# A change to a kernel

A Trainium2 kernel in raw Bass. Each change is traced through the code before it is run; then its result is given, and at the end why.

## The inputs

From the reference program:

~~~python
kernel_name = 'mk_dlrm_tower_d1_rec_r8_6da897'
~~~

The reference program's inputs, by name, type and shape:

~~~text
dense_ctx: float32 [2048, 16]
ids: int32 [2048, 39]
tbl_0: float32 [125000, 16]
tbl_1: float32 [125000, 16]
tbl_2: float32 [1250, 16]
tbl_3: float32 [125000, 16]
tbl_4: float32 [1000, 16]
tbl_5: float32 [1250, 16]
tbl_6: float32 [12500, 16]
tbl_7: float32 [1000, 16]
tbl_8: float32 [1000, 16]
tbl_9: float32 [125000, 16]
tbl_10: float32 [1250, 16]
tbl_11: float32 [1250, 16]
tbl_12: float32 [12500, 16]
tbl_13: float32 [1000, 16]
tbl_14: float32 [12500, 16]
tbl_15: float32 [1000, 16]
tbl_16: float32 [125000, 16]
tbl_17: float32 [125000, 16]
tbl_18: float32 [12500, 16]
tbl_19: float32 [12500, 16]
tbl_20: float32 [125000, 16]
tbl_21: float32 [1000, 16]
tbl_22: float32 [12500, 16]
tbl_23: float32 [12500, 16]
tbl_24: float32 [125000, 16]
tbl_25: float32 [12500, 16]
tbl_26: float32 [12500, 16]
tbl_27: float32 [12500, 16]
tbl_28: float32 [1250, 16]
tbl_29: float32 [12500, 16]
tbl_30: float32 [1000, 16]
tbl_31: float32 [1250, 16]
tbl_32: float32 [12500, 16]
tbl_33: float32 [1250, 16]
tbl_34: float32 [1000, 16]
tbl_35: float32 [12500, 16]
tbl_36: float32 [1000, 16]
tbl_37: float32 [1000, 16]
tbl_38: float32 [125000, 16]
W_top1: float32 [272, 512]
b_top1: float32 [512]
W_top2: float32 [512, 256]
b_top2: float32 [256]
W_top3: float32 [256, 1]
L0_rec_w0: float32 [39, 39, 128]
L0_rec_w1: float32 [39, 64, 128]
L0_rec_w2: float32 [39, 64, 128]
L0_rec_b0: float32 [128]
L0_rec_b1: float32 [128]
L0_rec_b2: float32 [128]
~~~

## The kernel

This version passes the check below. Lines that stand in the diff are not repeated here, as marked.

~~~python
from contextlib import ExitStack
import concourse.bass as bass
from concourse import mybir
P = 128
B = 2048
F = 39
D = 16
S = 128
HALF = S // 2
BT = B // P
LANES = 4
Q = D // LANES
CHUNK = LANES * P
CHUNKS = BT * Q
PARTS = 3
ROT = 3
ROWS0 = ROT * F
ROTATIONS = list(range(1, (F + 1) // 2)) + [0]
T0 = -(-len(ROTATIONS) // ROT)
T1 = (F + 1) // 2
# ... lines 21 to 28 stand in the diff
M1 = H1 // P
M2 = H2 // P
NB = 512
VOCAB = [125000, 125000, 1250, 125000, 1000, 1250, 12500, 1000, 1000, 125000, 1250, 1250, 12500, 1000, 12500,
         1000, 125000, 125000, 12500, 12500, 125000, 1000, 12500, 12500, 125000, 12500, 12500, 12500, 1250,
         12500, 1000, 1250, 12500, 1250, 1000, 12500, 1000, 1000, 125000]
ALU = mybir.AluOpType
ACT = mybir.ActivationFunctionType
# ... lines 37 to 47 stand in the diff
        def ps(name, shape, dt=F32):
# ... lines 49 to 108 stand in the diff
        s_h1r = sem("s_h1r")
        s_h2 = sem("s_h2")
        s_h2r = sem("s_h2r")
# ... lines 112 to 187 stand in the diff
                    pool.tensor_tensor(lanesum[:, :, :], r[:, :, 0:half], r[:, :, half:], ALU.add) \
                        .then_inc(s_add, 1)
                    pool.wait_ge(s_add, done + 1)
                else:
                    pool.tensor_tensor(lanesum[:, :, :], lanesum[:, :, :], r[:, :, 0:half], ALU.add) \
                        .then_inc(s_add, 1)
                    pool.wait_ge(s_add, done + 1)
                    pool.tensor_tensor(lanesum[:, :, :], lanesum[:, :, :], r[:, :, half:], ALU.add) \
                        .then_inc(s_add, 1)
                    pool.wait_ge(s_add, done + 2)
                pool.sem_inc(s_sum, 1)
# ... lines 199 to 273 stand in the diff
                act.wait_ge(s_xt, n + 1)
                wait_past(act, s_sel, I0 * n)
                nc.scalar.activation(x0parts[:, :], ps_xt[0:PARTS * F, :], ACT.Copy).then_inc(s_x0, 1)
            def stack_copy(n, made):
# ... lines 278 to 310 stand in the diff
            for q in range(Q):
                step(0, q)
# ... lines 313 to 327 stand in the diff
                    if m == 0:
                        wait_past(act, s_y, n)
                    nc.scalar.activation(hidden[:, M1 + m, :], z[:, :], ACT.Relu,
                                         bias=bt2_sb[:, m:m + 1]).then_inc(s_h2r, 1)
                act.wait_ge(s_y, n + 1)
                nc.scalar.activation(y_sb[0:1, bass.ds(NB * n, NB)], ps_z2[0:1, :], ACT.Copy).then_inc(s_yc, 1)
            mlp(0)
            with act.Fori(1, B // NB) as n:
                mlp(n)
        @block.tensor
        def _(pe):
            def transposes(n, q):
                wait_past(pe, s_x0, n)
                for d in range(LANES):
# ... lines 342 to 419 stand in the diff
                    for k in range(M1):
                        pe.wait_ge(s_h1r, M1 * n + k + 1)
                        last = nc.tensor.matmul(z[:, :], wt2_sb[:, k, P * m:P * (m + 1)], hidden[:, k, :],
                                                start=k == 0, stop=k == M1 - 1)
                    last.then_inc(s_h2, 1)
                wait_past(pe, s_yc, n)
                for k in range(M2):
                    pe.wait_ge(s_h2r, M2 * n + k + 1)
                    last = nc.tensor.matmul(ps_z2[0:1, :], wt3_sb[:, k:k + 1], hidden[:, M1 + k, :],
                                            start=k == 0, stop=k == M2 - 1)
                last.then_inc(s_y, 1)
            mlp(0)
            with pe.Fori(1, B // NB) as n:
                mlp(n)
def kernel(**inputs):
    import ml_dtypes
    import numpy as np
    import concourse.bacc as bacc
    from concourse.bass_utils import run_bass_kernel_spmd as run
    f32 = np.float32
    x = {k: np.asarray(v) for k, v in inputs.items()}
    w0 = x["L0_rec_w0"]
    w0a, w0b = np.zeros((P, T0, S), f32), np.zeros((P, T0, S), f32)
    sel = np.zeros((PARTS * F, 2 * I0, P), ml_dtypes.bfloat16)
    h = np.arange(F)
    rows = [part * F for part in range(PARTS)]
    for i in range(ROT):
        for r0 in rows:
            sel[r0 + h, 0, i * F + h] = 1
    for n, r in enumerate(ROTATIONS):
        t, i = divmod(n, ROT)
        k = (h + r) % F
        w0a[i * F + h, t] = w0[h, k]
        if r:
            w0b[i * F + h, t] = w0[k, h]
        for r0 in rows:
            sel[r0 + k, 1 + t, i * F + h] = 1
    def pairs(w):
        full = np.zeros((2 * T1, HALF, S), f32)
        full[:F] = w
        return np.ascontiguousarray(full.reshape(T1, P, S).transpose(1, 0, 2))
    swap = np.r_[HALF:S, 0:HALF]
    cin_bias = np.stack([x["L0_rec_b0"], x["L0_rec_b1"][swap], x["L0_rec_b2"]], axis=1)
    wt1 = x["W_top1"][np.r_[swap, S:S + S + DENSE]]
    arrays = {
        "ids": np.ascontiguousarray(x["ids"].reshape(BT, P, F)),
        "dense_t": np.ascontiguousarray(x["dense_ctx"].T),
        "sel": sel,
        "ident": np.eye(P, dtype=ml_dtypes.bfloat16),
        "w0a": w0a,
        "w0b": w0b,
        "w1": pairs(x["L0_rec_w1"][:, :, swap]),
        "w2": pairs(x["L0_rec_w2"]),
        "cin_bias": np.ascontiguousarray(cin_bias),
        "wt1": np.ascontiguousarray(wt1),
        "bt1": np.ascontiguousarray(x["b_top1"].reshape(M1, P).T),
        "wt2": x["W_top2"],
        "bt2": np.ascontiguousarray(x["b_top2"].reshape(M2, P).T),
        "wt3": np.ascontiguousarray(x["W_top3"].reshape(M2, P).T),
    }
    tables = {f"tbl_{f}": x[f"tbl_{f}"] for f in range(F)}
    nc = bacc.Bacc("TRN2", target_bir_lowering=False, num_devices=1)
    def dram(name, a):
        return nc.dram_tensor(name, a.shape, mybir.dt.from_np(a.dtype), kind="ExternalInput").ap()
    tbl_aps = [dram(f"tbl_{f}", tables[f"tbl_{f}"]) for f in range(F)]
    aps = {name: dram(name, a) for name, a in arrays.items()}
    out = nc.dram_tensor("out", (B, 1), F32, kind="ExternalOutput").ap()
    x0rows = nc.dram_tensor("x0rows", (2, 2 * T1, CHUNK), F32, kind="Internal").ap()
    dlrm_tower(nc, tbl_aps, x0rows=x0rows, out=out, **aps)
    arrays.update(tables)
    r = run(nc, [arrays], core_ids=[0])
    return r.results[0]["out"]
~~~

## The check

Each version is built for the chip and then run in the instruction-level simulator with its race detector on. The run must end, and the outputs must be finite and agree with the reference within bounds. A version can fail by a data race, a semaphore race, a deadlock, NaN or inf, wrong values, a read of memory that it has not written, or a refusal by the build. The simulator fills memory that was never written with NaN and refuses most reads of bytes that still belong to an earlier tile.

## Change 1, to the kernel above

~~~diff
--- before.py
+++ after.py
@@ -21,8 +21,12 @@
 I0 = (T0 + 1) // 2
 I1 = T1 // 2
 TWICE = 4
-ITEMS = I0 + 2 * I1
-RING = 6
+PRODS = 6
+SPLITS = 6
+SPLIT_PLACE = 7
+SELECT_PLACE = 5
+STACK_PLACE = 9
+LAG = 3
 H1 = 512
 H2 = 256
 DENSE = 16
@@ -37,11 +41,31 @@
 F32 = mybir.dt.float32
 BF16 = mybir.dt.bfloat16
 I32 = mybir.dt.int32
-assert I0 % 2 == 0 and I1 % 2 == 0 and ITEMS % RING == 0 and Q % 2 == 0
+F32R = mybir.dt.float32r
+WHOLE, V, G = "whole", "V", "G"
+KINDS1 = [G, V, G, V, G, V, G, V, G]
+KINDS2 = [G, V, G, G, V, G, G, V, G]
+LAYER1 = [(1, j, kind) for j, kind in enumerate([WHOLE] + KINDS1)]
+LAYER0 = [(0, j, WHOLE) for j in range(I0)]
+LAYER2 = [(2, j, kind) for j, kind in enumerate([WHOLE] + KINDS2)]
+ITEMS = LAYER1 + LAYER0 + LAYER2
+LAST_ITEMS = LAYER1 + LAYER2
+def count(items, kinds):
+    return sum(kind in kinds for _, _, kind in items)
+NI = len(ITEMS)
+NS = count(ITEMS, (V, G))
+NV = count(ITEMS, (V,))
+NG = count(ITEMS, (G,))
+SPLIT_AT = [k for k, (_, _, kind) in enumerate(ITEMS) if kind != WHOLE]
+SW = 2 * (I1 - 1)
+assert I0 % 2 == 0 and Q % 2 == 0 and NI % PRODS == 0 and NS % SPLITS == 0
 def wait_past(eng, sem, value):
     if not isinstance(value, int) or value > 0:
         eng.wait_ge(sem, value)
-def dlrm_tower(nc, tables, ids, dense_t, sel, ident, w0a, w0b, w1, w2, cin_bias, wt1, bt1, wt2, bt2, wt3, x0rows, out):
+def first_item(c):
+    return I0 + NI * c
+def dlrm_tower(nc, tables, ids, dense_t, sel, ident, w0a, w0b, w1, w2, cin_bias, wt1, bt1, wt2, bt2, wt3,
+               x0rows, out):
     with ExitStack() as ctx:
         def sb(name, shape, dt=F32):
             return ctx.enter_context(nc.sbuf_tensor(name, shape, dt))
@@ -49,60 +73,75 @@
             return ctx.enter_context(nc.psum_tensor(name, shape, dt))
         def sem(name):
             return ctx.enter_context(nc.semaphore(name))
-        sel_sb = sb("sel_sb", [PARTS * F, 2 * I0, P], BF16)
+        sel_buf = sb("sel_buf", [P, I0 * P])
         ident_sb = sb("ident_sb", [P, P], BF16)
-        w0a_sb = sb("w0a_sb", [P, T0, S])
-        w0b_sb = sb("w0b_sb", [P, T0, S])
         w0_sb = sb("w0_sb", [P, T0, S])
-        w1_sb = sb("w1_sb", [P, T1, S])
-        w2_sb = sb("w2_sb", [P, T1, S])
+        w1_sb = sb("w1_sb", [P, 2, S])
+        w2_sb = sb("w2_sb", [P, 2, S])
+        w_hi = sb("w_hi", [P, 2, SW, S], F32R)
+        w_lo = sb("w_lo", [P, 2, SW, S], F32R)
         cb_sb = sb("cb_sb", [P, 3])
-        wt1_sb = sb("wt1_sb", [P, 2, H1])
-        wt1d_sb = sb("wt1d_sb", [DENSE, H1])
-        dense_sb = sb("dense_sb", [DENSE, B])
-        wt2_sb = sb("wt2_sb", [P, M1, H2])
         wt3_sb = sb("wt3_sb", [P, M2])
         bt1_sb = sb("bt1_sb", [P, M1])
         bt2_sb = sb("bt2_sb", [P, M2])
         ids_sb = sb("ids_sb", [P, F], I32)
         emb = sb("emb", [P, F, D])
-        rem = sb("rem", [P, F, D])
-        rem2 = sb("rem2", [P, F, D])
         parts = sb("parts", [P, D, PARTS * F], BF16)
         x0parts = sb("x0parts", [PARTS * F, CHUNK], BF16)
         x0stack = sb("x0stack", [P, CHUNK])
-        x0rep = sb("x0rep", [P, I1 + TWICE, 2, CHUNK])
-        hidden = x0rep[:, 0:I1, :, :].rearrange("p a b n -> p (a b) n")
-        maps1 = sb("maps1", [P, CHUNK])
-        maps2 = sb("maps2", [P, CHUNK])
-        prod = sb("prod", [P, RING, 2, CHUNK])
+        x0rep = sb("x0rep", [P, TWICE + I1, 2, CHUNK])
+        prod = sb("prod", [P, PRODS, 2, CHUNK])
+        hi = sb("hi", [P, SPLITS, 2, CHUNK], F32R)
+        lo = sb("lo", [P, SPLITS, 2, CHUNK], F32R)
         direct = sb("direct", [P, 2, 2, CHUNK])
         lanesum = sb("lanesum", [P, 2, CHUNK // 2])
         logit = sb("logit", [P, 2, B])
-        y_sb = sb("y_sb", [1, B])
-        ps_sel = ps("ps_sel", [P, 2, 2, CHUNK])
+        ps_sel = ps("ps_sel", [P, 2, CHUNK])
+        maps1 = ps("maps1", [P, CHUNK])
+        maps2 = ps("maps2", [P, CHUNK])
         ps_z0 = ps("ps_z0", [P, CHUNK])
         ps_z1 = ps("ps_z1", [P, CHUNK])
         ps_z2 = ps("ps_z2", [P, CHUNK])
         ps_xt = ps("ps_xt", [P, CHUNK], BF16)
+        sel_sb = sel_buf[0:PARTS * F, :].bitcast(BF16).rearrange("p (g m) -> p g m", m=P)
+        stage0 = prod[:, 0:2, :, :].rearrange("p a b n -> p (a b n)")[:, 0:2 * T0 * S] \
+            .rearrange("p (a g m) -> p a g m", a=2, m=S)
+        stage = x0rep[:, 0:5, :, :].rearrange("p a b n -> p (a b n)")[:, 0:2 * SW * S] \
+            .rearrange("p (a g m) -> p a g m", a=2, m=S)
+        once = x0rep[:, 0:TWICE, :, :].rearrange("p a b n -> p (a b n)")
+        dense_sb = once[0:DENSE, 0:B]
+        wt1_sb = once[:, B:B + 2 * H1].rearrange("p (k m) -> p k m", k=2)
+        wt2_sb = once[:, B + 2 * H1:B + 2 * H1 + M1 * H2].rearrange("p (k m) -> p k m", k=M1)
+        wt1d_sb = sel_buf[0:DENSE, 0:H1]
+        hidden = x0rep[:, TWICE:2 * TWICE, :, :].rearrange("p a b n -> p (a b) n")
+        y_sb = direct[0:1, :, :, :].rearrange("p a b n -> p (a b n)")
+        ps_h1 = (ps_sel[:, 0, :], ps_sel[:, 1, :], maps1[:, :], maps2[:, :])
+        s_ids = sem("s_ids")
         s_cin_w = sem("s_cin_w")
+        s_mlp_c = sem("s_mlp_c")
         s_mlp_w = sem("s_mlp_w")
-        s_ids = sem("s_ids")
+        s_store = sem("s_store")
+        s_rep = [sem(f"s_rep{j}") for j in range(I1)]
         s_gather = sem("s_gather")
         s_w0 = sem("s_w0")
+        s_whi = sem("s_whi")
+        s_wlo = sem("s_wlo")
         s_step = sem("s_step")
         s_split = sem("s_split")
         s_xt = sem("s_xt")
         s_x0 = sem("s_x0")
         s_sel = sem("s_sel")
         s_stack = sem("s_stack")
-        s_store = sem("s_store")
-        s_rep = [sem(f"s_rep{j}") for j in range(I1)]
         s_prod = sem("s_prod")
+        s_hi = sem("s_hi")
+        s_lov = sem("s_lov")
+        s_log = sem("s_log")
         s_used = sem("s_used")
-        s_relu0 = sem("s_relu0")
-        s_relu1 = sem("s_relu1")
-        s_relu2 = sem("s_relu2")
+        s_maps1 = sem("s_maps1")
+        s_maps2 = sem("s_maps2")
+        s_direct0 = sem("s_direct0")
+        s_direct1 = sem("s_direct1")
+        s_direct2 = sem("s_direct2")
         s_add = sem("s_add")
         s_sum = sem("s_sum")
         s_h1 = sem("s_h1")
@@ -112,76 +151,102 @@
         s_y = sem("s_y")
         s_yc = sem("s_yc")
         s_out = sem("s_out")
-        CIN_LOADS = 7
-        MLP_LOADS = 7
+        CIN_LOADS = 9
         ADDS = 2 * Q
         block = ctx.enter_context(nc.Block())
-        def base(c):
-            return I0 + ITEMS * c
         def pair(parity, j):
-            return x0rep[:, I1 + j if parity and j < TWICE else j, :, :]
+            return x0rep[:, j if parity and j < TWICE else TWICE + j, :, :]
+        def wait_lo(eng, kind, c, items, k):
+            if kind == V:
+                eng.wait_ge(s_lov, NV * c + count(items[:k + 1], (V,)))
+            else:
+                eng.wait_ge(s_log, NG * c + count(items[:k + 1], (G,)))
+        def wait_split_free(eng, c, items, k):
+            before = count(items[:k], (V, G)) - SPLITS
+            if before >= 0:
+                at = [i for i, (_, _, kind) in enumerate(items) if kind != WHOLE][before]
+                eng.wait_ge(s_used, first_item(c) + at + 1)
+            elif not isinstance(c, int) or c > 0:
+                eng.wait_ge(s_used, first_item(c - 1) + SPLIT_AT[before + NS] + 1)
+        def split_slot(items, k):
+            return count(items[:k], (V, G)) % SPLITS
+        def make_lo(eng, op, c, items, k, done):
+            slot = split_slot(items, k)
+            eng.wait_ge(s_hi, NS * c + count(items[:k + 1], (V, G)))
+            wait_split_free(eng, c, items, k)
+            op(lo[:, slot, :, :], prod[:, (I0 + k) % PRODS, :, :], hi[:, slot, :, :].bitcast(F32),
+               ALU.subtract).then_inc(done, 1)
         @block.sync
         def _(sp):
             def replicate(n, parity):
                 sp.wait_ge(s_stack, n + 1)
                 sp.nop(nofuse=True)
                 if not isinstance(n, int) or n > 1:
-                    sp.wait_ge(s_prod, base(n - 1))
+                    sp.wait_ge(s_prod, first_item(n - 1))
                     sp.nop(nofuse=True)
                 sp.dma_start(x0rows[parity], x0stack[0:2 * T1, :]).then_inc(s_store, 16)
                 sp.wait_ge(s_store, 16 * (n + 1))
                 sp.nop(nofuse=True)
                 for j in range(I1):
                     if not isinstance(n, int) or n > 0:
-                        sp.wait_ge(s_prod, base(n - 1) + j + 1 + (0 if j < TWICE else I1 + I0))
+                        sp.wait_ge(s_prod, first_item(n - 1) + j + 1 + (0 if j < TWICE else I1 + I0))
                         sp.nop(nofuse=True)
                     for i in range(2):
                         rows = x0rows[parity, 4 * j + i:4 * j + i + 3:2, :]
                         sp.dma_start(pair(parity, j)[HALF * i:HALF * (i + 1), :, :],
                                      rows[None, :, :].broadcast_to([HALF, 2, CHUNK])).then_inc(s_rep[j], 16)
-            def next_ids(t):
-                sp.wait_ge(s_gather, 16 * F * (t + 1))
+            def load_ids(t):
+                sp.wait_ge(s_gather, 16 * F * t)
                 sp.nop(nofuse=True)
-                sp.dma_start(ids_sb[:, :], ids[bass.ds(t + 1, 1), :, :].rearrange("o p f -> (o p) f")) \
+                sp.dma_start(ids_sb[:, :], ids[bass.ds(t, 1), :, :].rearrange("o p f -> (o p) f")) \
                     .then_inc(s_ids, 16)
+            def step(t, q):
+                replicate(Q * t + q + 1, (q + 1) % 2)
             sp.dma_start(ids_sb[:, :], ids[0]).then_inc(s_ids, 16)
-            for dst, src in ((sel_sb[:, :, :], sel), (ident_sb[:, :], ident), (w0a_sb[:, :, :], w0a),
-                             (w0b_sb[:, :, :], w0b), (w1_sb[:, :, :], w1), (w2_sb[:, :, :], w2),
-                             (cb_sb[:, :], cin_bias)):
+            for dst, src in ((stage[:, 0, :, :], w1[:, 2:, :]), (stage[:, 1, :, :], w2[:, 2:, :]),
+                             (stage0[:, 0, :, :], w0a), (stage0[:, 1, :, :], w0b),
+                             (sel_sb, sel), (ident_sb[:, :], ident), (w1_sb[:, :, :], w1[:, 0:2, :]),
+                             (w2_sb[:, :, :], w2[:, 0:2, :]), (cb_sb[:, :], cin_bias)):
                 sp.dma_start(dst, src).then_inc(s_cin_w, 16)
-            for dst, src in ((wt1_sb[:, :, :], wt1[0:2 * P, :].rearrange("(k p) m -> p k m", p=P)),
-                             (wt1d_sb[:, :], wt1[2 * P:, :]), (dense_sb[:, :], dense_t),
-                             (wt2_sb[:, :, :], wt2.rearrange("(k p) m -> p k m", p=P)),
-                             (wt3_sb[:, :], wt3), (bt1_sb[:, :], bt1), (bt2_sb[:, :], bt2)):
-                sp.dma_start(dst, src).then_inc(s_mlp_w, 16)
+            for dst, src in ((wt3_sb[:, :], wt3), (bt1_sb[:, :], bt1), (bt2_sb[:, :], bt2)):
+                sp.dma_start(dst, src).then_inc(s_mlp_c, 16)
+            load_ids(1)
+            sp.wait_ge(s_wlo, 2)
             replicate(0, 0)
-            next_ids(0)
-            for q in range(Q):
-                replicate(q + 1, (q + 1) % 2)
-            with sp.Fori(1, BT - 1) as t:
-                next_ids(t)
-                for q in range(Q):
-                    replicate(Q * t + q + 1, (q + 1) % 2)
+            step(0, 0)
+            step(0, 1)
+            with sp.Fori(0, BT - 2) as t:
+                load_ids(t + 2)
+                for q in range(2, Q):
+                    step(t, q)
+                for q in range(2):
+                    step(t + 1, q)
+            for q in range(2, Q):
+                step(BT - 2, q)
             for q in range(Q - 1):
-                replicate(Q * (BT - 1) + q + 1, (q + 1) % 2)
+                step(BT - 1, q)
+            sp.wait_ge(s_prod, first_item(CHUNKS - 1))
+            sp.dma_start(dense_sb, dense_t).then_inc(s_mlp_w, 16)
+            sp.dma_start(wt1_sb, wt1[0:2 * P, :].rearrange("(k p) m -> p k m", p=P)).then_inc(s_mlp_w, 16)
+            sp.dma_start(wt2_sb, wt2.rearrange("(k p) m -> p k m", p=P)).then_inc(s_mlp_w, 16)
+            sp.wait_ge(s_sel, I0 * CHUNKS)
+            sp.dma_start(wt1d_sb, wt1[2 * P:, :]).then_inc(s_mlp_w, 16)
             sp.wait_ge(s_yc, B // NB)
-            sp.dma_start(out.rearrange("b o -> o b"), y_sb[:, :]).then_inc(s_out, 16)
+            sp.dma_start(out.rearrange("b o -> o b"), y_sb).then_inc(s_out, 16)
             sp.wait_ge(s_out, 16)
         @block.gpsimd
         def _(pool):
-            def gather(t):
-                pool.wait_ge(s_ids, 16 * (t + 1))
-                pool.nop(nofuse=True)
-                for f in range(F):
+            def gather(t, fields):
+                for f in fields:
                     pool.indirect_dma_start(
                         emb[:, f, :], None, tables[f][:, :],
                         bass.IndirectOffsetOnAxis(ap=ids_sb[:, f:f + 1], axis=0)).then_inc(s_gather, 16)
             def lane_sums(t, q):
                 c, half = Q * t + q, CHUNK // 2
                 r = direct[:, q % 2, :, :]
-                pool.wait_ge(s_relu0, 3 * (c + 1))
-                pool.wait_ge(s_relu1, 3 * (c + 1))
-                pool.wait_ge(s_relu2, c + 1)
+                pool.wait_ge(s_direct0, c + 1)
+                pool.wait_ge(s_direct1, c + 1)
+                pool.wait_ge(s_direct2, c + 1)
                 done = ADDS * t + (2 * q - 1 if q else 0)
                 wait_past(pool, s_add, done)
                 if q == 0:
@@ -199,75 +264,129 @@
                 if q == Q - 1:
                     pool.tensor_tensor(logit[:, :, bass.ds(P * t, P)], lanesum[:, :, 0:P], lanesum[:, :, P:half],
                                        ALU.add).then_inc(s_add, 1)
-            gather(0)
-            def tile(t):
-                pool.wait_ge(s_split, t + 1)
-                gather(t + 1)
-                for q in range(Q):
-                    lane_sums(t, q)
-            tile(0)
-            with pool.Fori(1, BT - 1) as t:
-                tile(t)
-            for q in range(Q):
-                lane_sums(BT - 1, q)
+            def step(t, q, tile=None, fields=(), items=ITEMS):
+                c = Q * t + q
+                mine = [k for k, (_, _, kind) in enumerate(items) if kind == G]
+                late = [k for k in mine if items[k][0] == 2]
+                fields = list(fields)
+                for k in mine:
+                    if k == late[0]:
+                        if q:
+                            lane_sums(t, q - 1)
+                        elif not isinstance(t, int) or t > 0:
+                            lane_sums(t - 1, Q - 1)
+                        if fields:
+                            pool.wait_ge(s_ids, 16 * (tile + 1))
+                            pool.nop(nofuse=True)
+                            pool.wait_ge(s_split, tile)
+                            pool.nop(nofuse=True)
+                            gather(tile, fields[:3])
+                            fields = fields[3:]
+                    make_lo(pool, pool.tensor_tensor, c, items, k, s_log)
+                    if k in late and fields:
+                        take = -(-len(fields) // (len(late) - late.index(k)))
+                        gather(tile, fields[:take])
+                        fields = fields[take:]
+                assert not fields
+            quarters = [range(F * i // 4, F * (i + 1) // 4) for i in range(4)]
+            pool.wait_ge(s_ids, 16)
+            gather(0, range(F))
+            step(0, 0, 1, range(0, F // 2))
+            step(0, 1, 1, range(F // 2, F))
+            with pool.Fori(0, BT - 2) as t:
+                step(t, 2, t + 2, quarters[0])
+                step(t, 3, t + 2, quarters[1])
+                step(t + 1, 0, t + 2, quarters[2])
+                step(t + 1, 1, t + 2, quarters[3])
+            step(BT - 2, 2)
+            step(BT - 2, 3)
+            for q in range(Q - 1):
+                step(BT - 1, q)
+            step(BT - 1, Q - 1, items=LAST_ITEMS)
+            lane_sums(BT - 1, Q - 1)
         @block.vector
         def _(dve):
             def split(t):
                 dve.wait_ge(s_gather, 16 * F * (t + 1))
-                steps = ((emb, None), (rem, emb), (rem2, rem))
-                for i, (src, before) in enumerate(steps):
+                for i in range(PARTS):
+                    part = parts[:, :, F * i:F * (i + 1)].rearrange("p d f -> p f d")
                     if i:
-                        dve.wait_ge(s_step, 5 * t + 2 * i - 1)
-                        nc.vector.tensor_tensor(
-                            src[:, :, :], before[:, :, :],
-                            parts[:, :, F * (i - 1):F * i].rearrange("p d f -> p f d"),
-                            ALU.subtract).then_inc(s_step, 1)
                         dve.wait_ge(s_step, 5 * t + 2 * i)
-                    last = nc.vector.tensor_copy(parts[:, :, F * i:F * (i + 1)].rearrange("p d f -> p f d"),
-                                                 src[:, :, :])
-                    last.then_inc(s_step, 1)
-                dve.wait_ge(s_step, 5 * t + 5)
+                    nc.vector.tensor_copy(part, emb[:, :, :]).then_inc(s_step, 1)
+                    dve.wait_ge(s_step, 5 * t + 2 * i + 1)
+                    if i < PARTS - 1:
+                        nc.vector.tensor_tensor(emb[:, :, :], emb[:, :, :], part, ALU.subtract) \
+                            .then_inc(s_step, 1)
                 nc.vector.sem_inc(s_split, 1)
-            def product(item, slot, tiles, in0, in1):
-                wait_past(dve, s_used, item + 1 - RING)
-                nc.vector.tensor_tensor(prod[:, slot, 0:tiles, :], in0, in1, ALU.mult).then_inc(s_prod, 1)
+            def wait_prod_free(c, items, k):
+                if k >= PRODS:
+                    c, items, k = c, items, k - PRODS
+                elif isinstance(c, int) and c == 0:
+                    wait_past(dve, s_used, I0 + k - PRODS + 1)
+                    return
+                else:
+                    c, items, k = c - 1, ITEMS, NI + k - PRODS
+                kind = items[k][2]
+                if kind == WHOLE:
+                    dve.wait_ge(s_used, first_item(c) + k + 1)
+                else:
+                    wait_lo(dve, kind, c, items, k)
             def twice(x):
                 return x[:, None, :].broadcast_to([P, 2, CHUNK])
-            def layer0(n, first, slot):
+            def rotate(n, j, slot):
                 dve.wait_ge(s_stack, n + 1)
-                for k in range(I0):
-                    dve.wait_ge(s_sel, I0 * n + k + 1)
-                    if k == 0:
-                        args = (1, x0stack[:, None, :], ps_sel[:, 0, 1:2, :])
-                    else:
-                        args = (2, twice(x0stack), ps_sel[:, k % 2, :, :])
-                    product(first + k, (slot + k) % RING, *args)
-            def wide(c, parity, first, off, maps, ready, value):
-                dve.wait_ge(ready, value)
-                for j in range(I1):
-                    dve.wait_ge(s_rep[j], 32 * (c + 1))
-                    product(first + j, (I0 + off + j) % RING, 2, pair(parity, j), twice(maps))
-            def step(t, q, last=False):
+                dve.wait_ge(s_sel, I0 * n + j + 1)
+                if j == 0:
+                    nc.vector.tensor_tensor(prod[:, slot, 0, :], x0stack[:, :], ps_sel[:, 1, :],
+                                            ALU.mult).then_inc(s_prod, 1)
+                else:
+                    nc.vector.tensor_tensor(prod[:, slot, :, :], twice(x0stack), ps_sel[:, :, :],
+                                            ALU.mult).then_inc(s_prod, 1)
+            def product(c, parity, items, k):
+                layer, j, _ = items[k]
+                slot = (I0 + k) % PRODS
+                wait_prod_free(c, items, k)
+                if layer == 0:
+                    rotate(c + 1, j, slot)
+                    return
+                if j == 0:
+                    dve.wait_ge(s_maps1 if layer == 1 else s_maps2, 2 * (c + 1))
+                dve.wait_ge(s_rep[j], 32 * (c + 1))
+                nc.vector.tensor_tensor(prod[:, slot, :, :], pair(parity, j), twice(maps1 if layer == 1 else maps2),
+                                        ALU.mult).then_inc(s_prod, 1)
+            def step(t, q, items=ITEMS, split_next=False):
                 c = Q * t + q
-                wide(c, q % 2, base(c), 0, maps1, s_relu0, 3 * c + 2)
-                if q == Q - 2 and not last:
-                    dve.wait_ge(s_xt, c + 2)
-                    split(t + 1)
-                if not (last and q == Q - 1):
-                    layer0(c + 1, base(c) + I1, I0 + I1)
-                off = I1 if last and q == Q - 1 else I1 + I0
-                wide(c, q % 2, base(c) + off, off, maps2, s_relu1, 3 * c + 2)
+                for k in range(len(items)):
+                    product(c, q % 2, items, k)
+                    if k >= LAG and items[k - LAG][2] == V:
+                        make_lo(dve, nc.vector.tensor_tensor, c, items, k - LAG, s_lov)
+                    if k < LAG and (not isinstance(c, int) or c > 0) and ITEMS[NI + k - LAG][2] == V:
+                        make_lo(dve, nc.vector.tensor_tensor, c - 1, ITEMS, NI + k - LAG, s_lov)
+                    if k == SPLIT_PLACE and split_next:
+                        dve.wait_ge(s_xt, c + 2)
+                        split(t + 1)
+            dve.wait_ge(s_cin_w, 16 * CIN_LOADS)
+            nc.vector.tensor_tensor(w0_sb[:, :, :], stage0[:, 0, :, :], stage0[:, 1, :, :], ALU.add) \
+                .then_inc(s_w0, 1)
+            for layer in range(2):
+                dve.wait_ge(s_whi, layer + 1)
+                nc.vector.tensor_tensor(w_lo[:, layer, :, :], stage[:, layer, :, :],
+                                        w_hi[:, layer, :, :].bitcast(F32), ALU.subtract).then_inc(s_wlo, 1)
             split(0)
-            dve.wait_ge(s_cin_w, 16 * CIN_LOADS)
-            nc.vector.tensor_tensor(w0_sb[:, :, :], w0a_sb[:, :, :], w0b_sb[:, :, :], ALU.add).then_inc(s_w0, 1)
-            layer0(0, 0, 0)
+            dve.wait_ge(s_w0, 1)
+            for j in range(I0):
+                rotate(0, j, j)
             for q in range(Q):
-                step(0, q)
+                step(0, q, split_next=q == 2)
             with dve.Fori(1, BT - 1) as t:
                 for q in range(Q):
-                    step(t, q)
-            for q in range(Q):
-                step(BT - 1, q, last=True)
+                    step(t, q, split_next=q == 2)
+            for q in range(Q - 1):
+                step(BT - 1, q)
+            step(BT - 1, Q - 1, items=LAST_ITEMS)
+            for k in range(len(LAST_ITEMS) - LAG, len(LAST_ITEMS)):
+                if LAST_ITEMS[k][2] == V:
+                    make_lo(dve, nc.vector.tensor_tensor, CHUNKS - 1, LAST_ITEMS, k, s_lov)
         @block.scalar
         def _(act):
             def x0_copy(n):
@@ -278,33 +397,49 @@
                 act.wait_ge(s_sel, I0 * n + 1)
                 wait_past(act, s_prod, made)
                 wait_past(act, s_store, 16 * n)
-                nc.scalar.activation(x0stack[:, :], ps_sel[:, 0, 0, :], ACT.Copy).then_inc(s_stack, 1)
-            def relu(z, layer, lo, maps, dest, done):
-                other = HALF - lo
+                nc.scalar.activation(x0stack[:, :], ps_sel[:, 0, :], ACT.Copy).then_inc(s_stack, 1)
+            def relu_maps(z, layer, rows, maps, contracted, done):
+                act.wait_ge(s_used, contracted)
                 for at in (0, HALF):
-                    nc.scalar.activation(maps[at:at + HALF, :], z[lo:lo + HALF, :], ACT.Relu,
-                                         bias=cb_sb[lo:lo + HALF, layer:layer + 1]).then_inc(done, 1)
-                nc.scalar.activation(dest[other:other + HALF, :], z[other:other + HALF, :], ACT.Relu,
-                                     bias=cb_sb[other:other + HALF, layer:layer + 1]).then_inc(done, 1)
+                    nc.scalar.activation(maps[at:at + HALF, :], z[rows:rows + HALF, :], ACT.Relu,
+                                         bias=cb_sb[rows:rows + HALF, layer:layer + 1]).then_inc(done, 1)
+            def relu_direct(z, layer, rows, parity, done):
+                nc.scalar.activation(direct[rows:rows + HALF, parity, 0, :], z[rows:rows + HALF, :], ACT.Relu,
+                                     bias=cb_sb[rows:rows + HALF, layer:layer + 1]).then_inc(done, 1)
             def relu0(n, parity, contracted, summed):
+                relu_maps(ps_z0, 0, 0, maps1, contracted, s_maps1)
+                wait_past(act, s_sum, summed)
+                relu_direct(ps_z0, 0, HALF, parity, s_direct0)
+            def relu2(c, parity, contracted):
                 act.wait_ge(s_used, contracted)
-                wait_past(act, s_sum, summed)
-                relu(ps_z0, 0, 0, maps1, direct[:, parity, 0, :], s_relu0)
-            def step(t, q, last=False):
+                nc.scalar.activation(direct[:, parity, 1, :], ps_z2[:, :], ACT.Relu,
+                                     bias=cb_sb[:, 2:3]).then_inc(s_direct2, 1)
+            def round_hi(c, items, k):
+                act.wait_ge(s_prod, first_item(c) + k + 1)
+                wait_split_free(act, c, items, k)
+                nc.scalar.activation(hi[:, split_slot(items, k), :, :], prod[:, (I0 + k) % PRODS, :, :],
+                                     ACT.Copy).then_inc(s_hi, 1)
+            def step(t, q, items=ITEMS):
                 c = Q * t + q
-                more = not (last and q == Q - 1)
-                skip = 0 if more else I0
-                if more:
-                    x0_copy(c + 1)
-                    stack_copy(c + 1, base(c))
-                act.wait_ge(s_used, base(c) + I1)
-                relu(ps_z1, 1, HALF, maps2, direct[:, q % 2, 0, :], s_relu1)
-                if more:
-                    relu0(c + 1, (q + 1) % 2, base(c) + I1 + I0, c)
-                act.wait_ge(s_used, base(c) + ITEMS - skip)
-                nc.scalar.activation(direct[:, q % 2, 1, :], ps_z2[:, :], ACT.Relu,
-                                     bias=cb_sb[:, 2:3]).then_inc(s_relu2, 1)
+                more = items is ITEMS
+                for k, (layer, j, kind) in enumerate(items):
+                    if kind != WHOLE:
+                        round_hi(c, items, k)
+                    if layer == 1 and j == 3 and (not isinstance(c, int) or c > 0):
+                        relu2(c - 1, (q + 1) % 2, first_item(c))
+                    if layer == 1 and j == 4 and more:
+                        x0_copy(c + 1)
+                    if layer == 1 and j == STACK_PLACE and more:
+                        stack_copy(c + 1, first_item(c))
+                    if layer == 1 and j == I1 - 1:
+                        relu_maps(ps_z1, 1, HALF, maps2, first_item(c) + I1, s_maps2)
+                    if layer == 2 and j == 2:
+                        relu_direct(ps_z1, 1, 0, q % 2, s_direct1)
+                    if layer == 2 and j == 4 and more:
+                        relu0(c + 1, (q + 1) % 2, first_item(c) + I1 + I0, c)
             act.wait_ge(s_cin_w, 16 * CIN_LOADS)
+            for layer in range(2):
+                nc.scalar.activation(w_hi[:, layer, :, :], stage[:, layer, :, :], ACT.Copy).then_inc(s_whi, 1)
             x0_copy(0)
             stack_copy(0, 0)
             relu0(0, 0, I0, 0)
@@ -313,15 +448,17 @@
             with act.Fori(1, BT - 1) as t:
                 for q in range(Q):
                     step(t, q)
-            for q in range(Q):
-                step(BT - 1, q, last=True)
-            act.wait_ge(s_mlp_w, 16 * MLP_LOADS)
+            for q in range(Q - 1):
+                step(BT - 1, q)
+            step(BT - 1, Q - 1, items=LAST_ITEMS)
+            relu2(CHUNKS - 1, 1, first_item(CHUNKS - 1) + len(LAST_ITEMS))
+            act.wait_ge(s_mlp_c, 16 * 3)
             def mlp(n):
                 for m in range(M1):
                     act.wait_ge(s_h1, M1 * n + m + 1)
                     if m == 0:
                         wait_past(act, s_h2, M2 * n)
-                    nc.scalar.activation(hidden[:, m, :], ps_sel[:, m // 2, m % 2, :], ACT.Relu,
+                    nc.scalar.activation(hidden[:, m, :], ps_h1[m], ACT.Relu,
                                          bias=bt1_sb[:, m:m + 1]).then_inc(s_h1r, 1)
                 for m, z in enumerate((ps_z0, ps_z1)):
                     act.wait_ge(s_h2, M2 * n + m + 1)
@@ -342,78 +479,91 @@
                     last = nc.tensor.transpose(ps_xt[0:PARTS * F, P * d:P * (d + 1)],
                                                parts[:, LANES * q + d, :], ident_sb[:, :])
                 last.then_inc(s_xt, 1)
-            def select(g):
+            def select(n, g, made):
+                if g == 0:
+                    pe.wait_ge(s_x0, n + 1)
+                    wait_past(pe, s_stack, n)
+                if g == 1:
+                    pe.wait_ge(s_stack, n + 1)
+                wait_past(pe, s_prod, made)
                 for i in range(2):
-                    last = nc.tensor.matmul(ps_sel[:, g % 2, i, :], sel_sb[:, 2 * g + i, :], x0parts[:, :],
+                    last = nc.tensor.matmul(ps_sel[:, i, :], sel_sb[:, 2 * g + i, :], x0parts[:, :],
                                             start=True, stop=True)
                 last.then_inc(s_sel, 1)
-            def select0(n, k, made):
-                if k == 0:
-                    pe.wait_ge(s_x0, n + 1)
-                    wait_past(pe, s_stack, n)
-                if k == 2:
-                    pe.wait_ge(s_stack, n + 1)
-                wait_past(pe, s_prod, made)
-                select(k)
-            def contract(item, slot, w, tiles, z, first, final):
+            def whole(item, slot, w, tiles, z, first, final):
                 pe.wait_ge(s_prod, item + 1)
                 for i, tile in enumerate(tiles):
                     last = nc.tensor.matmul(z[:, :], w[:, tile, :], prod[:, slot, i, :],
                                             start=first and i == 0, stop=final and i == len(tiles) - 1)
                 last.then_inc(s_used, 1)
-            def layer0(n, item, slot):
-                wait_past(pe, s_relu0, 3 * n)
-                for k in range(I0):
-                    tiles = (0,) if k == 0 else (2 * k - 1, 2 * k)
-                    contract(item + k, (slot + k) % RING, w0_sb, tiles, ps_z0, k == 0, k == I0 - 1)
-            def step(t, q, last=False):
+            def layer0(n, j, item, slot):
+                if j == 0:
+                    wait_past(pe, s_direct0, n)
+                whole(item, slot, w0_sb, (0,) if j == 0 else (2 * j - 1, 2 * j), ps_z0, j == 0, j == I0 - 1)
+            def contract(c, items, k):
+                layer, j, kind = items[k]
+                item, slot = first_item(c) + k, (I0 + k) % PRODS
+                if layer == 0:
+                    layer0(c + 1, j, item, slot)
+                    return
+                z, w = (ps_z1, w1_sb) if layer == 1 else (ps_z2, w2_sb)
+                if j == 0:
+                    wait_past(pe, s_direct1 if layer == 1 else s_direct2, c)
+                if kind == WHOLE:
+                    whole(item, slot, w, (0, 1), z, j == 0, False)
+                    return
+                at, row = split_slot(items, k), layer - 1
+                tiles = (2 * j - 2, 2 * j - 1)
+                pe.wait_ge(s_hi, NS * c + count(items[:k + 1], (V, G)))
+                for i, tile in enumerate(tiles):
+                    for w in (w_lo, w_hi):
+                        nc.tensor.matmul(z[:, :], w[:, row, tile, :], hi[:, at, i, :], start=False, stop=False)
+                wait_lo(pe, kind, c, items, k)
+                for i, tile in enumerate(tiles):
+                    last = nc.tensor.matmul(z[:, :], w_hi[:, row, tile, :], lo[:, at, i, :],
+                                            start=False, stop=j == I1 - 1 and i == 1)
+                last.then_inc(s_used, 1)
+            def step(t, q, items=ITEMS):
                 c = Q * t + q
-                n = c + 1
-                more = not (last and q == Q - 1)
-                b = base(c)
+                more = items is ITEMS
                 if more:
                     if q == Q - 1:
                         pe.wait_ge(s_split, t + 2)
-                    transposes(n, (q + 1) % Q)
-                wait_past(pe, s_relu1, 3 * c)
-                before = {3: 0, 4: 1, 8: 2, 9: 3}
-                for j in range(I1):
-                    if more and j in before:
-                        k = before[j]
-                        select0(n, k, b if k < 2 else b + I1 + k - 1)
-                    contract(b + j, (I0 + j) % RING, w1_sb, (2 * j, 2 * j + 1), ps_z1, j == 0, j == I1 - 1)
-                if more:
-                    layer0(n, b + I1, I0 + I1)
-                    b = b + I0
-                wait_past(pe, s_relu2, c)
-                for j in range(I1):
-                    slot = (I0 + I1 + (I0 if more else 0) + j) % RING
-                    contract(b + I1 + j, slot, w2_sb, (2 * j, 2 * j + 1), ps_z2, j == 0, j == I1 - 1)
+                    transposes(c + 1, (q + 1) % Q)
+                for k in range(len(items)):
+                    g = k - SELECT_PLACE
+                    if more and 0 <= g < I0:
+                        select(c + 1, g, first_item(c) if g == 0 else first_item(c) + I1 + g)
+                    contract(c, items, k)
             pe.wait_ge(s_cin_w, 16 * CIN_LOADS)
             pe.wait_ge(s_split, 1)
             transposes(0, 0)
-            for k in range(I0):
-                select0(0, k, k - 1)
+            for g in range(I0):
+                select(0, g, g)
             pe.wait_ge(s_w0, 1)
-            layer0(0, 0, 0)
+            for j in range(I0):
+                layer0(0, j, j, j)
+            pe.wait_ge(s_wlo, 2)
             for q in range(Q):
                 step(0, q)
             with pe.Fori(1, BT - 1) as t:
                 for q in range(Q):
                     step(t, q)
-            for q in range(Q):
-                step(BT - 1, q, last=True)
-            pe.wait_ge(s_mlp_w, 16 * MLP_LOADS)
+            for q in range(Q - 1):
+                step(BT - 1, q)
+            step(BT - 1, Q - 1, items=LAST_ITEMS)
+            pe.wait_ge(s_mlp_c, 16 * 3)
+            pe.wait_ge(s_mlp_w, 16 * 4)
             pe.wait_ge(s_add, ADDS * BT)
-            pe.wait_ge(s_relu2, CHUNKS)
+            pe.wait_ge(s_direct2, CHUNKS)
             def mlp(n):
                 cols = bass.ds(NB * n, NB)
+                wait_past(pe, s_h1r, M1 * n)
                 for m in range(M1):
-                    wait_past(pe, s_h1r, M1 * n)
-                    z, ms = ps_sel[:, m // 2, m % 2, :], slice(P * m, P * (m + 1))
+                    ms = slice(P * m, P * (m + 1))
                     for k in range(2):
-                        nc.tensor.matmul(z, wt1_sb[:, k, ms], logit[:, k, cols], start=k == 0, stop=False)
-                    nc.tensor.matmul(z, wt1d_sb[:, ms], dense_sb[:, cols], start=False, stop=True) \
+                        nc.tensor.matmul(ps_h1[m], wt1_sb[:, k, ms], logit[:, k, cols], start=k == 0, stop=False)
+                    nc.tensor.matmul(ps_h1[m], wt1d_sb[:, ms], dense_sb[:, cols], start=False, stop=True) \
                         .then_inc(s_h1, 1)
                 wait_past(pe, s_h2r, M2 * n)
                 for m, z in enumerate((ps_z0, ps_z1)):
~~~

### Trace

1. The diff, in order.
 - Constants: items per chunk become a list with kinds WHOLE, V and G; PRODS=6, SPLITS=6, LAG=3.
 - Buffers: `w_hi`, `w_lo`, `hi`, `lo` are new F32R buffers. `maps1` and `maps2` move to PSUM, and `ps_sel` shrinks to two banks. Views `stage0`, `stage`, `once`, `hidden`, `y_sb` and `wt1d_sb` are laid over other buffers. `pair` now puts the odd-parity extra pairs at x0rep 0..3.
 - Semaphores: s_whi, s_wlo, s_hi, s_lov, s_log, s_maps1/2, s_direct0/1/2 and s_mlp_c are new.
 - Sync: loads reordered, ids loaded two tiles ahead, MLP operands loaded late into the views.
 - Pool: gathers split over steps, low parts of G items, lane sums one chunk late.
 - Vector: split in place in `emb`, low parts of V items three places late.
 - Scalar: rounding to `hi`, relus moved. Tensor: three F32R matmuls per tile, selects at k=5..8, new first-layer banks for the MLP.

2. Counts. ROTATIONS has 20 entries, so T0=7, I0=4, T1=20, I1=10. A chunk has 10+4+10=24 items (24%6=0), NS=18, NV=4+3=7, NG=5+6=11. SW=18 equals the tiles in `w1[:, 2:, :]`; `tiles = (2 * j - 2, 2 * j - 1)` runs 0..17.

3. Does SBUF hold it? Bytes per partition:
 - sel_buf 2048, ident 256, w0 3584, w1+w2 2048, w_hi+w_lo 36864: 44800.
 - cb 12, wt3 8, bt1 16, bt2 8, ids 156: 45000.
 - emb 2496, parts 3744, x0parts 1024, x0stack 2048: 54312.
 - x0rep 57344: 111656. prod, hi, lo 24576 each: 185384.
 - direct 8192, lanesum 2048, logit 16384: 212008.

 The Trainium skill's SBUF page gives about 208 KiB usable, 212992 bytes. There are fewer than 1,000 to spare, and rounding five small buffers up to 32 bytes adds only 88. PSUM: 2+1+1+3 banks plus the 1 KiB `ps_xt` fit eight.

4. Operands. `make_lo` on Pool touches only SBUF (`lo`, `prod`, `hi`). Each Vector product has one PSUM input (`maps1`, `maps2` or `ps_sel`) and one SBUF input, within the PSUM page's limit of one. Both sides of each split matmul are F32R. Nothing printed is illegal.

5. Does startup reuse staged bytes too early? `stage` covers x0rep 0..4 (4608 of 5120 floats). `replicate(0, 0)` writes 4..13 after `sp.wait_ge(s_wlo, 2)`, and each w_lo subtract waited on s_whi, so both readers of `stage` are done. `stage0` lies in prod slots 0 and 1; `dve.wait_ge(s_w0, 1)` stands before the first `rotate`. Closed.

6. Are prod slots freed correctly? Chunk 0, k=2 uses slot (4+2)%6=0 and waits s_used >= 4+2-6+1=1, prologue item 0. In a middle chunk, k=4 uses the slot of item 22 before it, kind V, whose low part is made at k=1. Every low part waits s_hi first, so waiting for it covers the Scalar read too. The last chunk flushes `range(17, 20)`, and item 18 is V. Closed.

7. Can the selects deadlock the item pipeline? PE at k=6 runs select g=1 and waits s_prod >= first_item+11, item 10. That slot belongs to item 4 (V), whose low part comes at k=7. Scalar must pass `round_hi` for item 9, split index 8, needing index 2 = item 3 used; PE has done items 0..5. `stack_copy` then raises s_stack. PE at k=8 needs item 12, whose slot is item 6's, with its low part made at k=9. The bank pair is free each time, since g waits for rotation g-1. No cycle.

8. Gathers. `load_ids(t+2)` waits s_gather 16*39*(t+2), the complete gather of t+1. Pool's gather of t+2 waits s_ids 16*(t+3) and s_split t+2. At t=0 that is 48 and 2; `split(1)` happens in chunk 2 at k=7, before Pool's k=15. The quarters 9, 10, 10, 10 sum to 39, and the last late item takes all that remain. The wait totals cannot be met early by the next tile's increments.

9. Accumulators and `direct`. z1 is rewritten only after s_direct1 >= c, z2 after s_direct2 >= c, z0 after s_direct0 >= n. `relu0(c+1)` waits s_sum >= c, so the same-parity chunk c-1 has been summed; Pool sums it at k=15 of chunk c, needing `relu2(c-1)`, which Scalar runs at layer 1, j=3. Closed.

10. The late MLP loads. After the last `replicate`, Sync runs `sp.wait_ge(s_prod, first_item(CHUNKS - 1))` and then `sp.dma_start(dense_sb, dense_t)`. `once` is `x0rep[:, 0:TWICE, :, :]`: dense fills indices 0 and 1 on partitions 0..15, wt1 index 2, wt2 index 3. Does any chunk still use 0..3? The last chunk is 63, tile 15, q=3, parity 3%2=1. `pair` returns `x0rep[:, j ...]` for odd parity with j<4, so indices 0..3 belong to chunk 63 itself.

11. Does the wait cover it? first_item(63)=4+24*63=1516. s_prod >= 1516 means the products through chunk 62 are finished; chunk 63's items 0..3, which read `pair(1, 0..3)`, are items 1516..1519 and need s_prod 1517..1520. Its layer 2 reads the same pairs again, ten items later in LAST_ITEMS. `replicate(63, 1)` for j=9 already waited first_item(62)+9+1+14=1516, so the added wait orders nothing new.

12. Does another line hold the DMA back? None stands between that wait and the three DMAs; `sp.wait_ge(s_sel, I0 * CHUNKS)` comes after them and guards only wt1d. Sync has no wait on s_rep either. Vector's `dve.wait_ge(s_rep[j], 32 * (c + 1))` orders the replicated data, not the dense DMA. The new writes are therefore unordered against the Vector reads, and against the replicate writes to the same bytes except as those happened to finish. The DMA page says two DMAs on one queue are not ordered. Layer 2's reads come many products later, so overwritten pairs are likely too.

13. Remaining tail. wt1d goes over sel_buf after all 256 selects. `hidden` uses x0rep 4..11 and `y_sb` uses `direct`, both written after PE's waits on s_add and s_direct2 for all chunks. These close.

14. Weighing. The space sum is tight but fits, and the item pipeline does not stall. The missing order between the MLP loads into x0rep 0..3 and chunk 63's reads exists on every schedule, and the race detector should report it before the output comparison. Wrong values would be its consequence. The forecast is a data race near the end of the run.

Verdict before the run: it fails with a data race (chance of passing: 4 in 100).

### Result

The version failed with a data race.

~~~text
RaceCondition: Single-core race (core 0)
WRITE(x0rep) without proper synchronization with prior op READ(x0rep) which is DVE instruction #2040, but this WRITE is only synchronized with DVE instructions through #2039. The current op is SDMA packets on HWDGE queue of SP (qSPDynamicHW) engines 0,1,2,3,4,5,6,7,8,9,10,11,12,13,14,15 (#1372 on engine 0).
Prior Instruction I-3470 : DVE TensorTensor wait:S[s_rep0]>=2048 out=[dt.float32@prod_set+4096:[[6144, 128], [1, 1024]]] in=[dt.float32@x0rep_set:[[14336, 128], [1, 1024]], dt.float32@maps1_set:[[512, 128], [0, 2], [1, 512]]] op=AluOpType.mult  update:S[s_prod]++1
Current Instruction I-752 :  SP DMACopy wait:S[s_prod]>=1516 out=[dt.float32@x0rep_set:[[14336, 16], [1, 2048]]] in=[dt.float32@dense_t_set:[[2048, 16], [1, 2048]]] queue=qSPDynamicHW mode=Copy oob_is_err=True cce_op=AluOpType.bypass single_packet=False ant_dge_precooked=True  update:S[s_mlp_w]+=16
~~~

## Trying a fix

Steps 10 to 12 found this fault. I-752 is the `dense_sb` load waiting for `S[s_prod]>=1516`; I-3470, DVE #2040, is item 1516, chunk 63's `pair(1, 0)` read, one past #2039. The odd last chunk leaves x0rep 4..7 free, so `once` belongs there and `hidden` in 0..3.

~~~diff
--- before.py
+++ after.py
@@ -109,10 +109,10 @@
         stage = x0rep[:, 0:5, :, :].rearrange("p a b n -> p (a b n)")[:, 0:2 * SW * S] \
             .rearrange("p (a g m) -> p a g m", a=2, m=S)
-        once = x0rep[:, 0:TWICE, :, :].rearrange("p a b n -> p (a b n)")
+        once = x0rep[:, TWICE:2 * TWICE, :, :].rearrange("p a b n -> p (a b n)")
         dense_sb = once[0:DENSE, 0:B]
         wt1_sb = once[:, B:B + 2 * H1].rearrange("p (k m) -> p k m", k=2)
         wt2_sb = once[:, B + 2 * H1:B + 2 * H1 + M1 * H2].rearrange("p (k m) -> p k m", k=M1)
         wt1d_sb = sel_buf[0:DENSE, 0:H1]
-        hidden = x0rep[:, TWICE:2 * TWICE, :, :].rearrange("p a b n -> p (a b) n")
+        hidden = x0rep[:, 0:TWICE, :, :].rearrange("p a b n -> p (a b) n")
         y_sb = direct[0:1, :, :, :].rearrange("p a b n -> p (a b n)")
         ps_h1 = (ps_sel[:, 0, :], ps_sel[:, 1, :], maps1[:, :], maps2[:, :])
~~~

Chunk 63 reads x0rep 0..3 and 8..13, and `s_prod` at 1516 covers chunk 62's last reads of 4..7, so all three loads are ordered. `hidden` needs six of its eight rows in 0..3 and is written only after the tensor engine has passed `s_direct2` at 64. Both views keep their size, and no wait or count changes. The remaining risk is a second fault in the MLP tail or wrong values, which the race hid. Chance of passing: 90 in 100.

The patched version deadlocked.

~~~text
DeadlockException: Deadlock detected!
simulate(): machine quiescent with 23 timeline(s) still parked — deadlock:
  core 0 I-1861: parked on SemWait { wait: SyncWait { sync_type: semaphore, id: 126, ant_name: Some("s_hi"), wait_mode: sem_ge_imm, wait_value: Some(1144), wait_reg: None }, receive_overhead_ns: 8 }
  core 0 I-3512: parked on SemWait { wait: SyncWait { sync_type: semaphore, id: 131, ant_name: Some("s_maps2"), wait_mode: sem_ge_imm, wait_value: Some(128), wait_reg: None }, receive_overhead_ns: 11 }
  core 0 I-4606: parked on SemWait { wait: SyncWait { sync_type: semaphore, id: 129, ant_name: Some("s_used"), wait_mode: sem_ge_imm, wait_value: Some(1526), wait_reg: None }, receive_overhead_ns: 8 }
  core 0 I-4607: parked on DeviceAcquire { device: Engine { engine: Activation, component: WAIT_STAGE }, role: OTHER, parts: DeviceParts { mask: 65535, mode: 0 } }
[cut]
~~~

### A second try, on top of the first

The `once` race is gone; a deadlock that it hid now shows. In the printed part of the message, which is cut, I-4606 waits for `s_used` 1526 = 1516+10, `relu_maps` in chunk 63. I-3512 waits for `s_maps2` 128, Vector's product k=10. I-1861 waits for `s_hi` 1144 = 18*63+10, the first split of layer 2. By the code, the tensor engine needs `s_lov` 7*63+4=445 for item 8, kind V. `items[k - LAG][2] == V` makes that low part only after product k=11. Full chunks place rotations at 10 and 11, but `LAST_ITEMS` begins layer 2 at k=10, so the cycle closes. Item 8's low part must come before product 10. Changing only the last chunk's place leaves the other chunks' order intact.

~~~diff
--- before.py
+++ after.py
@@ -359,6 +359,8 @@
                 for k in range(len(items)):
                     product(c, q % 2, items, k)
-                    if k >= LAG and items[k - LAG][2] == V:
-                        make_lo(dve, nc.vector.tensor_tensor, c, items, k - LAG, s_lov)
+                    for i, (_, _, kind) in enumerate(items):
+                        place = min(i + LAG, I1 - 1) if items is LAST_ITEMS and i < I1 else i + LAG
+                        if kind == V and place == k:
+                            make_lo(dve, nc.vector.tensor_tensor, c, items, i, s_lov)
                     if k < LAG and (not isinstance(c, int) or c > 0) and ITEMS[NI + k - LAG][2] == V:
                         make_lo(dve, nc.vector.tensor_tensor, c - 1, ITEMS, NI + k - LAG, s_lov)
~~~

In chunk 63 the low parts of items 6 and 8 now both follow product 9, in that order, so the `s_lov` counts stay right. Item 8 needs only `s_hi` for itself and item 2's split slot back. Then `s_used` reaches 1526, `s_maps2` 128, and layer 2 runs; its V items 12, 15 and 18 keep their places. Every low part is made once. The MLP tail has still not run to its end, so a race or wrong values there remain the main risk. Chance of passing: 88 in 100.

The patched version passed the check.

The pass confirms that the race and the deadlock are both gone, in the simulator only, as the patched version was not run on a chip. The run of the first try had already shown that the two view lines remove the reported race. The patch cures both faults: the loads keep their early wait, and chunk 63's order changes for item 8 alone. It gives up part of the change's lag there, one place in place of three, and adds no wait.

## Why change 1 failed

A write must be ordered after every earlier read of its bytes; the message and the code give this rule. Before the change `wt1_sb`, `wt2_sb` and `dense_sb` were buffers of their own, so their loads had no products' reads to wait for.

The missing order stands on a chip too: the Trainium skill's overview page says that engines synchronize only through semaphores, and layer 1 of chunk 63 may read indices 0 to 3 after the wait has passed. Actual corruption there is not run.

The second fault has its own rule: an engine that issues in order must not wait for something that depends on an instruction it issues later. The code shows this of Vector in the last chunk. Before the change there were no low parts, and the tensor engine used each product as soon as `s_prod` allowed.

The trace in hindsight. Steps 10 to 12 decided it: parity 1, indices 0 to 3, and a wait that stops at chunk 62.

False: step 14, "the item pipeline does not stall". Step 7's "No cycle" holds for the chunks with selects, which it treats, but no step traced the last chunk's shortened list for a stall. Step 13 is also wrong that `hidden` uses x0rep 4..11: the slice `TWICE:2 * TWICE` is 4..7, which does not change its conclusion.

The failing version held the deadlock too. Its race was reported first, and the run of the first try brought the deadlock out. Step 6 did look at `LAST_ITEMS`, but only at the low parts flushed after its end, not at item 8's, which falls due only after product k=11, inside layer 2.

The pass bears out the space sum of step 3 for the build.

To carry over. When late loads are laid over a double-buffered area, check which parity the last chunk uses and whether the wait counts its own reads. When the last chunk runs a shortened item list, rerun delayed work against it: a lag that clears a wait in the full list may not clear it there.
